# A change to a kernel

A Trainium2 kernel in raw Bass. Each change is traced through the code before it is run; then its result is given, and at the end why.

## The inputs

The reference program's inputs, by name, type and shape:

~~~text
x: float32 [12500, 32]
src: int32 [412500]
dst: int32 [412500]
edge_type_86: int32 [412500]
L0_gnn_attn_w: float32 [64]
L1_gnn_weight: float32 [16, 32, 32]
L1_gnn_w_comp: float32 [86, 16]
L1_gnn_self_loop_weight: float32 [32, 32]
L1_gnn_A1_w: float32 [32, 32]
L1_gnn_A1_b: float32 [32]
L1_gnn_A2_w: float32 [32, 32]
L1_gnn_A2_b: float32 [32]
L1_gnn_rel_emb: float32 [86, 32]
~~~

## The kernel

This version passes the check below. Parts that the changes do not touch are left out, as marked.

~~~python
from contextlib import ExitStack
import concourse.bass as bass
from concourse import mybir
fp32 = mybir.dt.float32
bf16 = mybir.dt.bfloat16
fp16 = mybir.dt.float16
fp32r = mybir.dt.float32r
u32 = mybir.dt.uint32
ALU = mybir.AluOpType
ACT = mybir.ActivationFunctionType
AX = mybir.AxisListType
P = 128
N, D, E = 12500, 32, 412500
RELS, BASES = 86, 16
J = 98
NP = P * J
K = 62
GROUPS = 52
T = K * GROUPS
EP = P * T
EB = 512
NEB = EP // EB
SB = 14
SH = SB // 2
# ... lines 25 to 27 left out
KT = T - GROUPS1 * K1
NE = 2
KG = K1 - NE
NB = 4
QUADS = GROUPS // NB
F0 = D + 1
W0 = D + 2
R8 = 8
NS = 16
RP = -(-RELS // R8)
SLOTS = RP * R8
X1 = R8
Y = D + 1
M1 = X1 + Y
W1 = M1 + R8 * D
STORED = (RP - 1) * W1 + M1 + (RELS - (RP - 1) * R8) * D
S1 = Y + 1
CN = S1 + SLOTS
CHUNKS = 7
TB = 3
JQ = J // CHUNKS
WC = RELS * D + CN
PB = 512 // D
BIG = 1.0e38
FAR = 4.0e6
SLOPE = 0.01
S0, H0 = 0, 1
PC, BATCH, PARTS0, PARTS1 = 18, 4, 2, 3
AHEAD0 = 6
KP = K - PC
LOWS, HIGHS, TALL = 8, 13, 2
FP = D + 1
COLS0 = (GROUPS - NB) * PC
BATCHES0 = COLS0 // BATCH
HT = HIGHS + HIGHS % 2
TAIL0 = 6
EPS = 1e-5
assert 2 * (GROUPS - NB + 1) == J and PB == 2 * R8 and CN % 2 == 0 and GROUPS1 % 2 == 0 and 0 < KT < K1
assert J == LOWS * (HIGHS - 1) + TALL and COLS0 % BATCH == 0 and 2 * BATCH <= PC - AHEAD0 + 1 and HIGHS <= NS
assert E <= EP and T * (P - 1) < E and N <= NP and EP % EB == 0 and J % SB == 0
class Order:
    def __init__(self, engine, sem):
        self.engine, self.sem, self.count = engine, sem, 0
    def done(self, ins):
        ins.then_inc(self.sem, 1)
        self.count += 1
        self.engine.wait_ge(self.sem, self.count)
def build(nc, x, src, dst, etype, attn_w, weight, w_comp, self_w, a1_w, a1_b, a2_w, a2_b, rel_emb, out):
    def dram(name, shape, dt=fp32):
        return nc.dram_tensor(name, shape, dt, kind="Internal").ap()
    src_d = dram("src_padded", (EP, 1), u32)
# ... lines 79 to 82 left out
    end_d = dram("end_of_partition", (1 + P,))
    feat0_d = dram("layer0_rows", (NP, F0))
    sdst_d = dram("dst_scores", (NP, 1))
    z0_d = dram("dst_score_at_starts", (EP, 1))
# ... lines 87 to 89 left out
    z1_d = dram("y_in_h_at_starts", (EP, Y))
    codes_d = dram("codes_of_built", (P, 3 * GROUPS1 * NE), fp16)
    r1_d = dram("layer1_scans", (EP, 2 * D))
    with ExitStack() as ctx:
        def sb(name, shape, dt=fp32):
            return ctx.enter_context(nc.sbuf_tensor(name, shape, dt))
        def rounded(name, shape, of, at):
            return nc.alloc_sbuf_tensor_at(name, shape, fp32r, offset=nc.lookup_mloc(of).addr + 4 * at)
        def sem(name):
            return ctx.enter_context(nc.semaphore(name))
# ... lines 100 to 104 left out
        ZW = K * Y // 2 + 1
# ... lines 106 to 138 left out
        ylast = sb("last_y_in_h", [P, Y])
        code_u = sb("code_u", [P, PC], u32)
        high_u = sb("high_u", [P, PC], u32)
        code = sb("code", [P, 2, PC], fp16)
        identh = sb("identity_h", [P, P], fp16)
        lowid_u = sb("low_id_u", [P, LOWS], u32)
        lowid = sb("low_id", [P, LOWS])
        rel_u = sb("slot_u", [P, NS], u32)
        slots = sb("slot", [P, NS])
        neglow = sb("minus_low_id", [P, LOWS])
        unit = one[:, 12:13]
        rel = sb("relation_of_edge", [P, 2, K1], u32)
# ... lines 151 to 154 left out
        LOW = 25800
        AW = LOW + T
        arena = sb("arena", [P, AW])
        sdst_e = arena[:, LOW:AW]
        def view(at, shape, dt=None):
            n = 1
            for s in shape:
                n *= s
            assert at + n <= AW
            v = arena[:, at:at + n]
            if dt is not None:
                v = v.bitcast(dt)
                shape = shape[:-1] + [shape[-1] * (2 if dt == bf16 else 1)]
            if len(shape) == 2:
                v = v.rearrange("p (a b) -> p a b", b=shape[1])
            if len(shape) == 3:
                v = v.rearrange("p (a b c) -> p a b c", b=shape[1], c=shape[2])
            return v
        place_at = [0]
        def take(shape, dt=None):
            v = view(place_at[0], shape, dt)
            n = 1
            for size in shape:
                n *= size
            place_at[0] += n
            return v
        srci, eti, dsti, dstf = (view(i * T, [T], dt) for i, dt in enumerate((u32, u32, u32, None)))
        samples = view(4 * T, [NEB])
        junk = sdst_e[:, 0:T]
        coded = sdst_e[:, 2400:2400 + 3 * GROUPS1 * NE // 2 + 1].bitcast(fp16)[:, 0:3 * GROUPS1 * NE]
        coded_n, coded_h = (coded[:, i * GROUPS1 * NE:(i + 1) * GROUPS1 * NE] for i in range(2))
        coded_r = coded[:, 2 * GROUPS1 * NE:3 * GROUPS1 * NE].rearrange("p (g e) -> p g e", e=NE)
        blocks = view(0, [SB, EB])
        le = view(SB * EB, [SH, EB])
        par = view(4 * T + NEB, [T], u32)
        sq0 = sdst_e[:, 0:J * D].rearrange("p (j c) -> p j c", c=D)
        rowi = eti
        z0 = view(0, [T])
        place_at[0] = 0
        g0_from_top = view(LOW - NB * K * F0, [NB, K, F0])
        g0 = [g0_from_top[:, NB - 1 - b, :, :] for b in range(NB)]
        feat0 = agg[:, :, :].rearrange("p j c -> p (j c)")[:, 0:J * F0].rearrange("p (j c) -> p j c", c=F0)
        r0 = take([K, W0])
        r0t = take([D + 1, K + 1])
# ... lines 199 to 204 left out
        m0 = take([2, K + 1])
        place_at[0] = -(-place_at[0] // 8) * 8
        onehot = [rounded(f"onehot{i}", [P, LOWS, BATCH * P], arena, place_at[0] + i * LOWS * BATCH * P)
                  for i in range(2)]
        place_at[0] += 2 * LOWS * BATCH * P
        HEAD = TALL * FP * HT + (TAIL0 - TALL) * FP * (HIGHS - 1)
        TAILS = (LOWS - TAIL0) * FP * (HIGHS - 1)
        heads = [rounded("part_high", [P, HEAD], shared, 0), rounded("part_low", [P, HEAD], h, 0)]
        tails = [rounded(f"part_tail{i}", [P, TAILS], arena, place_at[0] + i * TAILS) for i in range(PARTS0)]
        place_at[0] += PARTS0 * TAILS
        assert place_at[0] <= LOW - NB * K * F0 and HEAD <= WC and HEAD <= J * D and TAILS % 8 == 0
        def part_tall(i):
            return heads[i][:, 0:TALL * FP * HT].rearrange("p (a c b) -> p a c b", a=TALL, c=FP)
        def part_wide(i):
            return heads[i][:, TALL * FP * HT:HEAD].rearrange("p (a c b) -> p a c b", a=TAIL0 - TALL, c=FP)
        def part_tail(i):
            return tails[i][:, :].rearrange("p (a c b) -> p a c b", a=LOWS - TAIL0, c=FP)
        def part_of_low(i, a):
            if a < TALL:
                return part_tall(i)[:, a, :, :]
            if a < TAIL0:
                return part_wide(i)[:, a - TALL, :, :]
            return part_tail(i)[:, a - TAIL0, :, :]
        spare0 = agg[:, :, :].rearrange("p j c -> p (j c)")
        picked = [spare0[:, i * HIGHS * FP:(i + 1) * HIGHS * FP].rearrange("p (c a) -> p c a", c=FP) for i in range(2)]
        spare0 = spare0[:, 2 * HIGHS * FP:]
        high0 = [spare0[:, i * PC * HIGHS:(i + 1) * PC * HIGHS].rearrange("p (k a) -> p k a", a=HIGHS) for i in range(2)]
        spare0 = spare0[:, 2 * PC * HIGHS:]
        ct = spare0[:, 0:3 * P]
        cy, cn, cd, cf = (spare0[:, lo * P:hi * P] for lo, hi in ((3, 4), (4, 5), (5, 7), (7, 8)))
        tab = agg[:, :, :].rearrange("p j c -> p (j c)")[:, 0:J * F0].rearrange("p (j c) -> p j c", c=F0)
        tb = view(0, [TB, RP, W1])
        place_at[0] = TB * RP * W1
        hsp = take([J + 1, P], bf16)
        hT = take([TB, P], bf16)
        of_built = take([3 * GROUPS1 * NE // 2 + 1]).bitcast(fp16)
        code_n, high_n, code_r = (of_built[:, i * GROUPS1 * NE:(i + 1) * GROUPS1 * NE].rearrange(
            "p (g e) -> p g e", e=NE) for i in range(3))
        table1 = [take([J, D // 2], bf16)]
        centered = zeros[:, 0:JQ * D].rearrange("p (j c) -> p j c", c=D)
        squares = zeros[:, JQ * D:2 * JQ * D].rearrange("p (j c) -> p j c", c=D)
        place_at[0] = 0
        g1 = take([2, K1, W1])
        at, tiles = 0, []
        for a, b in ((K1, Y), (K1, 2 * D), (D, K1 + 1), (Y, K1 + 1), (D, KT + 1), (Y, KT + 1)):
            tiles.append(shared[:, at:at + a * b].rearrange("p (a b) -> p a b", b=b))
            at += a * b
        z1, r1, r1t, contx, r1t_tail, contx_tail = tiles
        after_tiles = at
        lg = take([K1])
# ... lines 255 to 257 left out
        LW = Y + R8
        pr = spare[:, 0:K1 * LW].rearrange("p (k c) -> p k c", c=LW)
        ct1 = spare[:, K1 * LW:K1 * LW + 2 * P]
        cn1 = spare[:, K1 * LW + 2 * P:K1 * LW + 3 * P]
        sums1 = view(0, [J, 2 * D])
        place_at[0] = 0
        def part(region, shape, dt=None):
            n, at = shape[-1], place_at[0]
            if len(shape) == 2:
                n *= shape[0]
            if dt is not None:
                n //= 2
            place_at[0] += n
            v = region[:, at:at + n]
            v = v if dt is None else v.bitcast(dt)
            return v if len(shape) == 1 else v.rearrange("p (a b) -> p a b", b=shape[1])
        built = agg[:, :, :].rearrange("p j c -> p (j c)")
        wbas = part(built, [BASES * D])[0:D, :]
# ... lines 276 to 284 left out
        high1 = part(built, [NE, NS])
        place_at[0] = K1 * LW + 3 * P
        table1.append(part(spare, [J, D], bf16))
        place_at[0] = after_tiles
        table1.append(part(shared, [J, D], bf16))
        onehot1 = part(shared, [LOWS, NE * P], bf16)
        xTs = view(J * 2 * D, [2, JQ * P])[0:D, :, :]
        ps = ctx.enter_context(nc.psum_tensor("ps", [P, 8, 512], fp32))
        counted = ps[:, 6:8, :].rearrange("p b c -> p (b c)")[:, 0:NEB]
# ... lines 294 to 298 left out
        b0t = by_column[:, 0:D * (K + 1)].rearrange("p (c k) -> p c k", k=K + 1)
        assert D * (K + 1) <= 4 * 512
        codes = ps[:, 4, 0:BATCH * P // 2].bitcast(fp16)
        neg0p, slope0 = (ps[:, 5, i * K:(i + 1) * K] for i in range(2))
        sum0 = ps[:, 5, 2 * K:3 * K + 1]
# ... lines 304 to 315 left out
        found1 = [ps[:, i, 0:HIGHS * D] for i in (2, 4, 5)[0:NE]]
        codes_n = ps[:, 3, 0:NE * P // 2].bitcast(fp16)
        codes_r = ps[:, 3, NE * P // 2:NE * P].bitcast(fp16)
        xTp = ps[0:D, 3, 0:P]
        coefp = ps[:, 3, P:P + NE * (BASES + Y)].rearrange("p (e c) -> p e c", c=BASES + Y)
# ... lines 321 to 348 left out
        s_var = sem("s_var")
        s_std = sem("s_std")
        s_sdst = sem("s_sdst")
        s_sdst_d = sem("s_sdst_d")
        s_feat0 = sem("s_feat0")
        s_feat0_d = sem("s_feat0_d")
        s_zero_d = sem("s_zero_d")
        s_zero1_d = sem("s_zero1_d")
        s_z0_d = sem("s_z0_d")
        s_z0 = sem("s_z0")
        s_z0p = sem("s_z0p")
        s_y0init = sem("s_y0init")
        s_idx_first = sem("s_idx_first")
        s_idx0 = [sem(f"s_idx0_{i}") for i in range(NB)]
        s_g0 = [sem(f"s_g0_{i}") for i in range(NB)]
        s_g0_free = sem("s_g0_free")
        s_tab = sem("s_tab")
        s_parts0 = sem("s_parts0")
        s_code = sem("s_code")
        s_codes = sem("s_codes")
        s_onehot = sem("s_onehot")
        s_found = sem("s_found")
        s_picked = sem("s_picked")
        s_d0 = sem("s_d0")
        s_x0 = sem("s_x0")
        s_sde = sem("s_sde")
        s_scan0 = sem("s_scan0")
        s_r0 = sem("s_r0")
        s_r0_d = [sem(f"s_r0_d{i}") for i in range(NB)]
        s_r0_free = sem("s_r0_free")
        s_cin = sem("s_cin")
        s_ct = sem("s_ct")
        s_cd = sem("s_cd")
        s_cx = sem("s_cx")
        s_cback = sem("s_cback")
        s_cb = sem("s_cb")
        s_crow = sem("s_crow")
        s_ce = sem("s_ce")
        s_cex = sem("s_cex")
        s_cfix = sem("s_cfix")
        s_cfix_d = sem("s_cfix_d")
        s_src_d = sem("s_src_d")
        s_wparts = sem("s_wparts")
# ... lines 392 to 444 left out
        STEP = 2 * TB
        ready = [0] + list(range(TB + 1, J - 1, STEP)) + [J]
        PARTS = len(ready) - 1
        part_of = [q for q in range(PARTS) for _ in range(ready[q], ready[q + 1])]
        cols = [0] + [r - 1 for r in ready[1:-1]] + [J]
        assert all(c % TB == 0 for c in cols[:-1]) and max(b - a for a, b in zip(ready, ready[1:])) <= JQ
        AHEAD = 2 * JQ
        ZEROED = 16 * (GROUPS + J // 2)
        INDEX, START = 10, 10
# ... lines 454 to 457 left out
        def sums_landed(q):
            return 16 * (ready[q + 1] - ready[q] + JQ)
        def edges(ap, lo, hi):
            return ap[lo * T:hi * T].rearrange("(p t) -> p t", t=T)
        def nodes(ap, lo, hi):
            return ap[lo * J:hi * J, :].rearrange("(p j) c -> p j c", j=J)
        def flat(ap):
            return ap.rearrange("p c k -> p (c k)")
        def by_edge(ap):
            return ap[:, :, 1:].rearrange("p c k -> p k c")
        def spread(ap, shape):
            return ap.unsqueeze(len(ap.shape)).to_broadcast(shape)
        block = ctx.enter_context(nc.Block())
        @block.sync
# ... lines 472 to 480 left out
            def load_edges(tile, ap, landed):
                ap = ap.bitcast(u32)
                for lo, hi in cuts:
                    sp.dma_start(tile[lo:hi, :], edges(ap, lo, hi)).then_inc(landed, 16)
                sp.dma_start(tile[whole:P, 0:e_rest],
                             ap[whole * T:E].rearrange("(p t) -> p t", p=1)).then_inc(landed, 16)
# ... lines 487 to 549 left out
            def store0(b, g, turn):
                sp.wait_ge(s_r0, g + 1)
                if g + NB < GROUPS:
                    sp.dma_start(idx[:, b, :], src_c[:, bass.ds((g + NB) * K, K)]).then_inc(s_idx0[b], 16)
                sp.dma_start(r0_c[:, bass.ds(g * K, K), :], r0).then_inc(s_r0_d[b], 16)
                sp.wait_ge(s_r0_d[b], 16 * turn)
                sp.sem_inc(s_r0_free, 1)
                sp.dma_start(z1_h[:, bass.ds(g * 2, 2), :], zeros[:, 0:K * Y // 2].unsqueeze(1).to_broadcast([P, 2, K * Y // 2])) \
                    .then_inc(s_zero1_d, 16)
            t_j = table_d.rearrange("(p j r) c -> p j (r c)", j=J, r=RP)
            def clear_unused(g):
                sp.dma_start(t_j[:, bass.ds(g * 2, 2), STORED:RP * W1],
                             zeros[:, 0:RP * W1 - STORED].unsqueeze(1).to_broadcast([P, 2, RP * W1 - STORED])) \
                    .then_inc(s_zero1_d, 16)
# ... lines 564 to 574 left out
            def store_table(b, n):
                sp.wait_ge(s_ev_act, 6 * n + 12)
                sp.wait_ge(s_ev_dve, 3 * n + 6)
                sp.dma_start(t_j[:, bass.ds(n, 1), 0:STORED].rearrange("p a c -> p (a c)"),
                             tb[:, b, :, :].rearrange("p r c -> p (r c)")[:, 0:STORED]).then_inc(s_tb[b], 16)
# ... lines 580 to 600 left out
            def load1(at, k=K1):
                sp.dma_start(z1[:, 0:k, :], z1_c[:, bass.ds(at, k), :]).then_inc(s_z1, 16)
            def load_rel(b, at, k=K1):
                sp.dma_start(rel[:, b, 0:k], rel_c[:, bass.ds(at, k)]).then_inc(s_rel[b], 16)
            def store1(b, g, turn, k=K1):
                sp.wait_ge(s_r1, g + 1)
                sp.dma_start(r1_c[:, bass.ds(g * K1, k), :], r1[:, 0:k, :]).then_inc(s_r1_d[b], 16)
                sp.wait_ge(s_r1_d[b], 16 * turn)
                sp.sem_inc(s_r1_free, 1)
# ... lines 610 to 651 left out
        def _(pool):
            def gather(tile, table, index, done):
                pool.indirect_dma_start(tile, None, table, bass.IndirectOffsetOnAxis(ap=index, axis=0)) \
                    .then_inc(done, 16)
            pool.iota(nid_u[:, :], [[1, J]], base=0, channel_multiplier=J).then_inc(s_pool_init, 1)
            pool.iota(cbase_u[:, :], [[0, 1]], base=0, channel_multiplier=T).then_inc(s_pool_init, 1)
            pool.iota(rel_u[:, :], [[1, NS]], base=0, channel_multiplier=0).then_inc(s_pool_init, 1)
            pool.iota(lowid_u[:, :], [[P, LOWS]], base=0, channel_multiplier=1).then_inc(s_pool_init, 1)
            pool.memset(ident[:, :], 0.0).then_inc(s_pool_init, 1)
            pool.wait_ge(s_pool_init, 5)
# ... lines 662 to 664 left out
            def first0(b, lo=0, hi=K):
                pool.wait_ge(s_idx_first, 1)
                for k in range(lo, hi):
                    gather(g0[b][:, k, :], feat0_d, idx[:, b, k:k + 1], s_g0[b])
# ... lines 669 to 676 left out
            for j in range(J):
                if j % SH == 0 and j >= SB:
                    pool.wait_ge(s_blk_used, j // SH - 1)
                gather(blocks[:, j % SB, :], dst_b, kblk[:, j:j + 1], s_blk[j // SH % 2])
# ... lines 681 to 683 left out
            def score_at_start(j):
                pool.indirect_dma_start(z0_d, bass.IndirectOffsetOnAxis(ap=scat[:, j:j + 1], axis=0),
                                        small[:, j:j + 1], None, bounds_check=EP - 1, oob_is_err=False) \
                    .then_inc(s_z0_d, 16)
# ... lines 688 to 701 left out
            def fix(rows, width, all_stored, groups, turn):
                pool.wait_ge(all_stored, groups + 1)
                gather(crow[:, 0:width], rows, cedge_u[:, 0:1], s_crow)
                pool.wait_ge(s_cfix, turn)
                pool.indirect_dma_start(rows, bass.IndirectOffsetOnAxis(ap=cedge_u[:, 0:1], axis=0),
                                        cfix[:, 0:width], None).then_inc(s_cfix_d, 16)
                pool.wait_ge(s_cfix_d, 16 * turn)
# ... lines 709 to 720 left out
            for b in range(2):
                pool.wait_ge(s_idx1[b], 16)
                pool.wait_ge(s_g1_free, b + 1)
                for k in range(KG):
                    if b == 0 and k == TB * RP:
                        pool.wait_ge(s_table1, 1)
                    gather(g1[:, b, k, :], table_d, idx[:, b, k:k + 1], s_g1[b])
# ... lines 728 to 745 left out
        def _(act):
# ... lines 747 to 750 left out
                act.wait_ge(s_var, i + 1)
                act.activation(rstd[:, at], small[:, at], ACT.Sqrt).then_inc(s_std, 1)
            act.wait_ge(s_in, 8 * 16)
            act.activation(dstf, dsti, ACT.Copy).then_inc(s_dstf, 1)
            act.wait_ge(s_pool_init, 6)
            act.activation(identb[:, :], ident[:, :], ACT.Copy).then_inc(s_identb, 1)
            act.wait_ge(s_wps, 1)
            per = 5
            for q in range(0, D, per):
                n = min(per, D - q)
                act.activation(wall[0:D, 0:RELS * D].rearrange("i (r o) -> i o r", o=D)[:, q:q + n, :],
                               ps[0:D, q // per, 0:n * RELS].rearrange("i (o r) -> i o r", r=RELS),
                               ACT.Copy).then_inc(s_wrel, 1)
            act.activation(wall[:, RELS * D:RELS * D + Y], ps[0:D + 1, 6, 3 * RELS:3 * RELS + Y], ACT.Copy)
            act.activation(wall[:, RELS * D + S1:RELS * D + S1 + RELS], ps[0:D + 1, 6, 2 * RELS:3 * RELS], ACT.Copy).then_inc(s_wrel, 1)
            act.wait_ge(s_wrel, 8)
            act.wait_ge(s_w, 112)
            act.activation(rest, wall[:, :], ACT.Copy).then_inc(s_wrel, 1)
            act.wait_ge(s_wparts, 1)
            act.wait_ge(s_z0, 16)
            act.activation(z0p, z0, ACT.Copy).then_inc(s_z0p, 1)
            def soft0(g, u):
                b = u % 2
                act.wait_ge(s_d0, g + 1)
                act.activation(x0b, d0[:, K:2 * K], ACT.Exp)
                act.activation(x0x[:, :, 1:K + 1], d0[:, 0:K].unsqueeze(1).to_broadcast([P, D + 1, K]), ACT.Exp) \
                    .then_inc(s_x0, 1)
                act.wait_ge(s_r0_free, g + 1)
                act.activation(r0[:, :, D + 1], m0[:, b, 1:K + 1], ACT.Copy)
                act.wait_ge(s_scan0, g + 1)
                act.activation(r0[:, :, 0:D + 1], by_edge(r0t), ACT.Copy).then_inc(s_r0, 1)
            for it in range(0, QUADS - 1):
                for u in range(NB):
                    soft0(NB * it + u, u)
            for u in range(NB):
                soft0(GROUPS - NB + u, u)
            act.wait_ge(s_cd, 1)
            act.activation(cd[0:D + 1, :], cd[0:D + 1, :], ACT.Exp).then_inc(s_cx, 1)
            act.wait_ge(s_ce, 1)
            act.activation(one[:, 9:11], one[:, 9:11], ACT.Exp).then_inc(s_cex, 1)
            def root(c):
                at = slice(ready[c], ready[c + 1])
                act.wait_ge(s_sqrt_in, 1 + c)
                act.activation(rstd[:, at], small[:, at], ACT.Sqrt).then_inc(s_sqrt, 1)
            root(0)
            act.sem_inc(s_ev_act, 6)
            def take_transposed(b):
                act.activation(hT[:, b, :], ps[:, 7, 0:2 * P], ACT.Copy).then_inc(s_hT, 1)
            act.wait_ge(s_tp, 1)
            take_transposed(0)
            def slot(n, b):
                act.wait_ge(s_tp, n + 2)
                act.wait_ge(s_pnode, n + 1)
                take_transposed((b + 1) % TB)
                act.wait_ge(s_tb_free, n + 1)
                for q in (0, 2, 4):
                    act.wait_ge(s_pbank, 6 * n + q + 1)
                    act.activation(tb[:, b, 2 * q:2 * q + 2, M1:W1], ps[:, q, :].rearrange("p (r c) -> p r c", r=2),
                                   ACT.Copy).then_inc(s_ev_act, 1)
                act.wait_ge(s_pnode, n + 2)
                act.activation(tb[:, b, :, X1:X1 + D], h[:, bass.ds(n, 1), :].to_broadcast([P, RP, D]),
                               ACT.Copy).then_inc(s_ev_act, 1)
                act.activation(tb[:, b, :, 0:X1], ps[:, 6, S1:CN].rearrange("p (r a) -> p r a", a=R8),
                               ACT.Copy).then_inc(s_ev_act, 1)
                act.activation(yhat[:, bass.ds(n, 1), :].rearrange("p a c -> p (a c)"), ps[:, 6, 0:Y],
                               ACT.Copy).then_inc(s_ev_act, 1)
            for c in range(PARTS):
                if c == 1:
# ... lines 819 to 827 left out
            def relation(b, turn, k=K1):
                act.wait_ge(s_rel[b], 16 * turn)
                act.activation(relp[b][:, 0:k], rel[:, b, 0:k], ACT.Copy)
            def y_starts(g, k=K1, same=contx, y=zp):
                act.activation(same[:, :, 1:], cont[:, bass.ds(g * K1, k)].unsqueeze(1).to_broadcast([P, Y, k]),
                               ACT.Copy)
                act.activation(y[:, :, 0], ylast[:, :], ACT.Copy)
                act.wait_ge(s_z1, 16 * (g + 1))
                act.activation(by_edge(y), z1[:, 0:k, :], ACT.Copy).then_inc(s_zp, 1)
            def flat_e(ap):
                return ap.rearrange("p e c -> p (e c)")
            def choose(g):
                act.wait_ge(s_spelled, g + 1)
                if g > 0:
                    act.wait_ge(s_found1, NE * g)
                for a in range(LOWS):
                    act.activation(onehot1[:, a, :], codes_n, ACT.Square, bias=neglow[:, a:a + 1])
                act.activation(flat_e(which_r), codes_r[0:RELS, :], ACT.Square, bias=neglow[0:RELS, 0:1]).then_inc(s_hot, 1)
                act.wait_ge(s_hot, 2 * g + 1)
                act.activation(onehot1, onehot1, ACT.Relu, scale=-1.0, bias=unit)
                act.activation(flat_e(which_r), flat_e(which_r), ACT.Relu, scale=-1.0, bias=unit[0:RELS, :]).then_inc(s_hot, 1)
            def fill(g):
                for e in range(NE):
                    act.wait_ge(s_turned, NE * g + e + 1)
                    if NE * g + e > 0:
                        act.wait_ge(s_based, NE * g + e)
                    act.activation(xT, xTp, ACT.Copy).then_inc(s_xT, 1)
                act.wait_ge(s_based, NE * (g + 1))
                if g > 0:
                    act.wait_ge(s_built, g)
                act.activation(coef, coefp, ACT.Copy).then_inc(s_fill, 1)
            def edges1(g, b, turn, k=K1, scanned=r1t, k_next=K1, same=contx, y=zp):
                if g + 1 < GROUPS1:
# ... lines 861 to 863 left out
                act.wait_ge(s_r1_free, g + 1)
                act.activation(r1[:, 0:k, D:2 * D], g1[:, b, 0:k, X1:X1 + D], ACT.Copy).then_inc(s_self, 1)
                if turn is not None:
                    relation(1 - b, turn, k_next)
# ... lines 868 to 870 left out
                if turn is not None:
                    y_starts(g + 1, k_next, same, y)
                act.activation(r1[:, 0:k, 0:D], by_edge(scanned), ACT.Copy).then_inc(s_r1, 1)
            act.wait_ge(s_yl, 1)
            act.wait_ge(s_tb_free, J + TB - 1)
            relation(0, 1)
            y_starts(0)
            act.wait_ge(s_relw, 1)
            act.activation(wrel[:, BASES:BASES + Y], relp1, ACT.Copy).then_inc(s_wrel1, 1)
            choose(0)
            fill(0)
# ... lines 882 to 885 left out
            edges1(GROUPS1 - 1, 1, PAIRS1 + 1, k_next=KT, same=contx_tail, y=zp_tail)
            edges1(GROUPS1, 0, None, KT, r1t_tail)
            for q in range(J // JQ):
                act.wait_ge(s_xlast, q + 1)
                if q > 1:
                    act.wait_ge(s_curr, q - 1)
                act.activation(xTs[:, q % 2, :], xTsp, ACT.Copy).then_inc(s_xlastT, 1)
        @block.tensor
        def _(pe):
            pe.wait_ge(s_w, 112)
            pe.wait_ge(s_kblk, 1)
            bas = basis.rearrange("b (i o) -> b i o", o=D)
            for q in range(D):
                nc.tensor.matmul(ps[0:D, q // 5, q % 5 * RELS:(q % 5 + 1) * RELS], bas[:, :, q], comp_t[:, :],
                                 start=True, stop=True)
            nc.tensor.matmul(ps[0:D + 1, 6, 3 * RELS:3 * RELS + Y], a2b[:, :], a1b[:, :], start=True, stop=True)
            nc.tensor.matmul(ps[0:D + 1, 6, 2 * RELS:3 * RELS], a1b[:, :], rel_t[:, :], start=True, stop=True) \
                .then_inc(s_wps, 1)
            pe.wait_ge(s_pool_init, 6)
            def spell(n):
                pe.wait_ge(s_code, (n * BATCH + BATCH - 1) // PC + 1)
                for c in range(BATCH):
                    g, i = divmod(n * BATCH + c, PC)
                    ins = nc.tensor.transpose(codes[:, c * P:(c + 1) * P],
                                              code[:, g % 2, i:i + 1].to_broadcast([P, P]), identh[:, :])
                ins.then_inc(s_codes, 1)
            def find(col):
                n, c = col // BATCH, col % BATCH
                if col >= 2:
                    pe.wait_ge(s_picked, col - 1)
                for a in range(LOWS):
                    wide = HT if a < TALL else HIGHS - 1
                    for i in range(PARTS0):
                        ins = nc.tensor.matmul(found[col % 2][:, :, 0:wide], onehot[n % 2][:, a, c * P:(c + 1) * P],
                                               part_of_low(i, a), start=a == 0 and i == 0,
                                               stop=a == LOWS - 1 and i == PARTS0 - 1)
                ins.then_inc(s_found, 1)
            pe.wait_ge(s_wrel, 8)
            pe.wait_ge(s_parts0, 1)
            spell(0)
            for n in range(BATCHES0):
                pe.wait_ge(s_onehot, n + 1)
                if n + 1 < BATCHES0:
                    spell(n + 1)
                for c in range(BATCH):
                    find(n * BATCH + c)
            pe.wait_ge(s_cin, 1)
            for i in range(3):
                ins = nc.tensor.transpose(ps[0:D + 1, 0, i * P:(i + 1) * P], cin[:, i, :], ident[:, :])
            ins.then_inc(s_ct, 1)
            pe.wait_ge(s_cback, 1)
            nc.tensor.transpose(ps[:, 1, 0:D + 1], cn[0:D + 1, :], ident[0:D + 1, 0:D + 1])
            nc.tensor.transpose(ps[:, 1, D + 1:2 * D + 2], cy[0:D + 1, :], ident[0:D + 1, 0:D + 1]) \
                .then_inc(s_cb, 1)
            pe.wait_ge(s_h1, 1)
            pe.wait_ge(s_identb, 1)
            pe.wait_ge(s_wplaced, 9 * 16)
            def transpose_slot(n):
                parts = hsp[:, bass.ds(n, 1), :].rearrange("p a c -> p (a c)")
                for i in range(2):
                    ins = nc.tensor.matmul(ps[:, 7, i * P:(i + 1) * P], parts[:, i * P:(i + 1) * P], identb[:, :],
                                           start=True, stop=True)
                ins.then_inc(s_tp, 1)
            transpose_slot(0)
            pe.nop(nofuse=True).then_inc(s_pnode, 1)
            def slot(n, b):
                pe.wait_ge(s_hT, n + 1)
                pe.nop(nofuse=True)
# ... lines 954 to 978 left out
            def base(g):
# ... lines 980 to 984 left out
                for e in range(NE):
                    ins = nc.tensor.transpose(codes_r[:, e * P:(e + 1) * P],
                                              code_r[:, g, e:e + 1].to_broadcast([P, P]), identh[:, :])
                ins.then_inc(s_spelled, 1)
                pe.wait_ge(s_hot, 2 * g + 2)
                if g > 0:
                    pe.wait_ge(s_built, g)
                for e in range(NE):
                    for a in range(LOWS):
                        wide = HIGHS if a < TALL else HIGHS - 1
                        for i in range(PARTS1):
                            rows = table1[i][:, a:a + LOWS * (wide - 1) + 1:LOWS, :]
                            ins = nc.tensor.matmul(found1[e][:, 0:wide * D], onehot1[:, a, e * P:(e + 1) * P], rows,
                                                   start=a == 0 and i == 0, stop=a == LOWS - 1 and i == PARTS1 - 1)
                    ins.then_inc(s_found1, 1)
                for e in range(NE):
                    pe.wait_ge(s_xrow, NE * g + e + 1)
# ... lines 1002 to 1015 left out
            for i in range(2):
                ins = nc.tensor.transpose(ps[0:D, 0, i * P:(i + 1) * P], cin[:, i, 0:D], ident[:, :])
            ins.then_inc(s_ct, 1)
            pe.wait_ge(s_cback, 2)
            nc.tensor.transpose(ps[:, 1, 0:D], cn1[0:D, :], ident[0:D, 0:D]).then_inc(s_cb, 1)
            for q in range(J // JQ):
# ... lines 1022 to 1024 left out
                for j in range(JQ):
                    ins = nc.tensor.transpose(xTsp[:, j * P:(j + 1) * P], sums1[:, q * JQ + j, D:2 * D], ident[:, :])
                ins.then_inc(s_xlast, 1)
                pe.wait_ge(s_xlastT, q + 1)
                if q > 1:
                    pe.wait_ge(s_out, q - 1)
                for j in range(JQ):
                    ins = nc.tensor.matmul(selfp[q % 2][:, j, :], xTs[:, q % 2, j * P:(j + 1) * P], wself, start=True,
                                           stop=True)
                ins.then_inc(s_curr, 1)
        @block.vector
        def _(v):
# ... lines 1037 to 1051 left out
            v.tensor_copy(nid[:, :], nid_u[:, :])
            v.tensor_copy(lowid[:, :], lowid_u[:, :])
            done(v.tensor_copy(cbase, cbase_u[:, :]))
            roots = [0]
# ... lines 1056 to 1085 left out
            v.tensor_copy(idx[:, :, :].rearrange("p b k -> p (b k)"), srci[:, 0:NB * K]).then_inc(s_idx_first, 1)
            def weighted(half):
                w = wattn[:, half * D:(half + 1) * D].unsqueeze(1).to_broadcast([P, J, D])
                done(v.tensor_tensor(sq0, h0, w, ALU.mult))
# ... lines 1090 to 1099 left out
            def built_of(ap):
                return ap[:, 0:GROUPS1 * K1].rearrange("p (g k) -> p g k", k=K1)[:, :, KG:K1]
            v.tensor_copy(coded_r, built_of(eti))
            done(v.memset(built_of(par), 0))
# ... lines 1104 to 1112 left out
            done(v.tensor_copy(n_of.bitcast(u32), r_of))
            done(v.tensor_scalar(a_of.bitcast(u32), n_of.bitcast(u32), LOWS - 1, None, ALU.bitwise_and))
            done(v.tensor_scalar(n_of.bitcast(u32), n_of.bitcast(u32), 3, None, ALU.logical_shift_right))
            v.tensor_copy(coded_h, n_of.bitcast(u32))
            v.scalar_tensor_tensor(out=coded_n, in0=a_of.bitcast(u32), scalar=float(P), in1=q_of, op0=ALU.mult,
                                   op1=ALU.add)
            v.memset(unit, 1.0)
            v.tensor_scalar(neglow[:, :], lowid[:, :], -1.0, None, ALU.mult).then_inc(s_coded, 1)
            v.wait_ge(s_coded, 1)
            done(v.tensor_copy(nidp, nid[:, :]))
# ... lines 1123 to 1129 left out
            v.wait_ge(s_dstf, 1)
            v.tensor_tensor(cont[:, 1:T], dstf[:, 1:T], dstf[:, 0:T - 1], ALU.is_equal)
            v.wait_ge(s_codes_d, 16)
            done(v.tensor_scalar(junk, dstf, dstf[:, 0:1], None, ALU.is_equal, ALU.add, accum_out=cnt))
            v.wait_ge(s_prev, 16)
            done(v.tensor_tensor(cont[:, 0:1], dstf[:, 0:1], prev, ALU.is_equal))
            v.tensor_scalar(full, cnt, float(T), None, ALU.is_equal)
            done(v.tensor_tensor(cedge, cbase, cnt, ALU.add))
            v.tensor_tensor(thr, full, cont[:, 0:1], ALU.mult)
            done(v.tensor_scalar(cedge_u[:, :], cedge, -1.0, None, ALU.add))
            for q in range(J // SH):
                v.wait_ge(s_blk[q % 2], 16 * SH * (q // 2 + 1))
                at, half = slice(q * SH, (q + 1) * SH), q % 2 * SH
                v.tensor_tensor(le, blocks[:, half:half + SH, :], spread(nidp[:, at], [P, SH, EB]), ALU.is_le) \
                    .then_inc(s_blk_used, 1)
                v.wait_ge(s_blk_used, q + 1)
# ... lines 1146 to 1149 left out
            def starts(at):
                done(v.tensor_tensor(nonempty[:, at], start[:, at], end[:, at], ALU.is_lt))
                done(v.tensor_scalar(kcnt[:, at], nonempty[:, at], -FAR, FAR, ALU.mult, ALU.add))
                v.tensor_tensor(scat[:, at], start[:, at], kcnt[:, at], ALU.add).then_inc(s_nodeidx, 1)
# ... lines 1154 to 1175 left out
            def landed0(g):
                return 16 * (K + KP * (g // NB))
            def scores0(g):
                u, b, at = g % NB, g % 2, bass.ds(g * K, K)
# ... lines 1180 to 1192 left out
            def weigh0(g):
                v.wait_ge(s_x0, g + 1)
                v.tensor_tensor(by_edge(b0t), g0[g % NB][:, :, H0:H0 + D], spread(x0b, [P, K, D]), ALU.mult) \
                    .then_inc(s_g0_free, 1)
                v.wait_ge(s_g0_free, g + 3)
            def scan0(g):
                if g > 0:
                    v.wait_ge(s_r0, g)
                v.tensor_tensor_scan(r0t[:, D, :], x0x[:, D, :], sum0, 0.0, ALU.mult, ALU.add)
                v.tensor_tensor_scan(flat(r0t[:, 0:D, :]), flat(x0x[:, 0:D, :]), flat(b0t), 0.0, ALU.mult, ALU.add) \
                    .then_inc(s_scan0, 1)
                v.wait_ge(s_scan0, g + 1)
            def take_codes(g):
                v.wait_ge(s_idx0[g % NB], 16 * (g // NB))
                of = idx[:, g % NB, KP:K]
                done(v.tensor_scalar(code_u[:, :], of, LOWS * P - 1, None, ALU.bitwise_and))
                v.tensor_copy(code[:, g % 2, :], code_u[:, :]).then_inc(s_code, 1)
                done(v.tensor_scalar(high_u[:, :], of, 10, None, ALU.logical_shift_right))
                done(v.tensor_tensor(high0[g % 2], spread(high_u[:, :], [P, PC, HIGHS]),
                                     slots[:, 0:HIGHS].unsqueeze(1).to_broadcast([P, PC, HIGHS]), ALU.is_equal))
            def mark(n, lows):
                v.wait_ge(s_codes, n + 1)
                for a in lows:
                    ins = v.tensor_scalar(onehot[n % 2][:, a, :], codes, lowid[:, a:a + 1], None, ALU.is_equal)
                if lows[-1] == LOWS - 1:
                    ins.then_inc(s_onehot, 1)
            def pick(g, i):
                col = (g - NB) * PC + i
                v.wait_ge(s_found, col + 1)
                v.tensor_tensor(picked[col % 2], found[col % 2][:, :, 0:HIGHS],
                                high0[g % 2][:, i, :].unsqueeze(1).to_broadcast([P, FP, HIGHS]),
                                ALU.mult).then_inc(s_picked, 1)
                v.wait_ge(s_picked, col + 1)
                done(v.tensor_reduce(g0[g % NB][:, KP + i, 0:FP], picked[col % 2],
                                     AX.X, ALU.add))
            scores0(0)
            weigh0(0)
            scan0(0)
            v.wait_ge(s_tab, 16)
            tab_low = tab[:, 0:LOWS * (HIGHS - 1), 0:FP].rearrange("p (b a) c -> p a c b", a=LOWS)
            tab_tall = tab[:, 0:LOWS * (HIGHS - 1), 0:FP].rearrange("p (b a) c -> p a c b", a=LOWS)[:, 0:TALL, :, :]
            tab_last = tab[:, LOWS * (HIGHS - 1):J, 0:FP]
            for i in range(PARTS0):
                corner = part_tall(i)[:, :, :, HIGHS - 1]
                pieces = ((part_tall(i)[:, :, :, 0:HIGHS - 1], tab_tall), (part_wide(i), tab_low[:, TALL:TAIL0, :, :]),
                          (part_tail(i), tab_low[:, TAIL0:LOWS, :, :]), (corner, tab_last))
                done(v.tensor_copy(part_tall(i)[:, :, :, HIGHS], zeros[:, 0:TALL * FP].rearrange("p (a c) -> p a c", a=TALL)))
                for to, of in pieces:
                    ins = v.tensor_copy(to, of)
                done(ins)
                if i < PARTS0 - 1:
                    for to, of in pieces:
                        ins = v.tensor_tensor(of, of, to.bitcast(fp32), ALU.subtract)
                    done(ins)
            v.tensor_copy(identh[:, :], ident[:, :]).then_inc(s_parts0, 1)
            take_codes(NB)
            mark(0, range(LOWS))
            per = LOWS // BATCH
            for g in range(1, GROUPS):
                to = g + NB - 1
                more = to < GROUPS
                scores0(g)
                for i in range(PC if more else 0):
                    n, c = divmod((to - NB) * PC + i, BATCH)
                    if i == AHEAD0 and to + 1 < GROUPS:
                        take_codes(to + 1)
                    if n + 1 < BATCHES0:
                        mark(n + 1, range(c * per, (c + 1) * per))
                    pick(to, i)
                    if i == 0:
                        weigh0(g)
                    if i == 1:
                        scan0(g)
                if not more:
                    weigh0(g)
                    scan0(g)
            F, C = D + 1, P - 1
            v.tensor_copy(cin[:, 0, :], r0t[:, :, K])
            v.tensor_copy(cin[:, 1, :], m0[:, 1, K:K + 1].to_broadcast([P, F]))
            v.tensor_scalar(cin[:, 2, :], thr.to_broadcast([P, F]), BIG, -BIG, ALU.mult, ALU.add).then_inc(s_cin, 1)
            v.tensor_scalar(cneg, cont[:, 0:1], BIG, -BIG, ALU.mult, ALU.add)
            v.memset(cd[0:F, :], 0.0)
            v.memset(cy[0:F, 0:1], -BIG)
            v.memset(cn[0:F, 0:1], 0.0)
            v.wait_ge(s_ct, 1)
            done(v.tensor_copy(ct[0:F, :], ps[0:F, 0, 0:3 * P]))
            sums, maxs, negs = (ct[0:F, i * P:i * P + C] for i in range(3))
            done(v.tensor_tensor_scan(cy[0:F, 1:P], negs, maxs, -BIG, ALU.add, ALU.max))
# ... lines 1281 to 1302 left out
            def finish(q):
# ... lines 1304 to 1312 left out
                blocks8 = hsp[:, at, :].rearrange("p j (a c) -> p j a c", c=D)
                def place(first, copies, part):
                    return v.tensor_copy(blocks8[:, :, first:first + copies, :],
                                         part.unsqueeze(2).to_broadcast([P, count, copies, D]))
                done(place(0, 3, h[:, at, :]))
# ... lines 1318 to 1325 left out
            def slot(n, b):
                v.wait_ge(s_tb_free, n + 1)
                for q in (1, 3, 5):
                    wide = min(PB, RELS - q * PB) * D
                    v.wait_ge(s_pbank, 6 * n + q + 1)
                    if wide == PB * D:
                        to, of = tb[:, b, 2 * q:2 * q + 2, M1:W1], ps[:, q, :].rearrange("p (r c) -> p r c", r=2)
                    else:
                        to, of = tb[:, b, 2 * q, M1:M1 + wide], ps[:, q, 0:wide]
                    v.tensor_copy(to, of).then_inc(s_ev_dve, 1)
# ... lines 1336 to 1365 left out
            def masks(g):
                done(v.tensor_tensor(high1[:, :, 0:HIGHS], slots[:, 0:HIGHS].unsqueeze(1).to_broadcast([P, NE, HIGHS]),
                                     spread(high_n[:, g, :], [P, NE, HIGHS]), ALU.is_equal))
            def pick_row(g, e):
                v.wait_ge(s_found1, NE * g + e + 1)
                done(v.tensor_tensor(picked1, found1[e].rearrange("p (a c) -> p a c", c=D),
                                     spread(high1[:, e, 0:HIGHS], [P, HIGHS, D]), ALU.mult))
                v.tensor_reduce(g1[:, g % 2, KG + e, X1:X1 + D], picked1.rearrange("p a c -> p c a"), AX.X, ALU.add) \
                    .then_inc(s_xrow, 1)
                v.wait_ge(s_xrow, NE * g + e + 1)
            def build_rows(g):
                v.wait_ge(s_fill, g + 1)
                done(v.tensor_tensor(by_rel, g1[:, g % 2, KG:K1, X1:M1], coef[:, :, BASES:BASES + Y], ALU.mult))
                v.tensor_reduce(g1[:, g % 2, KG:K1, 0], by_rel, AX.X, ALU.add)
                for e in range(NE):
                    done(v.tensor_tensor(by_base, based[e].rearrange("p (o b) -> p o b", b=BASES),
                                         coef[:, e, 0:BASES].unsqueeze(1).to_broadcast([P, D, BASES]), ALU.mult))
                    ins = v.tensor_reduce(g1[:, g % 2, KG + e, M1:M1 + D], by_base, AX.X, ALU.add)
                    if e < NE - 1:
                        done(ins)
                ins.then_inc(s_built, 1)
                v.wait_ge(s_built, g + 1)
            def messages(g, b, landed, k=K1, y=zp, same=contx, scanned=r1t):
# ... lines 1389 to 1454 left out
INPUTS = ["x", "src", "dst", "edge_type_86", "L0_gnn_attn_w", "L1_gnn_weight", "L1_gnn_w_comp",
          "L1_gnn_self_loop_weight", "L1_gnn_A1_w", "L1_gnn_A1_b", "L1_gnn_A2_w", "L1_gnn_A2_b", "L1_gnn_rel_emb"]
def kernel(**inputs):
# ... lines 1458 to 1462 left out
    for name in INPUTS:
        a = np.ascontiguousarray(inputs[name])
        arrays[f"in_{name}"] = a
        args.append(nc.dram_tensor(f"in_{name}", a.shape, mybir.dt.from_np(a.dtype), kind="ExternalInput").ap())
    args.append(nc.dram_tensor("out_0", (N, D), fp32, kind="ExternalOutput").ap())
# ... lines 1468 to 1471 left out
~~~

## The check

Each version is built for the chip and then run in the instruction-level simulator with its race detector on. The run must end, and the outputs must be finite and agree with the reference within bounds. A version can fail by a data race, a semaphore race, a deadlock, NaN or inf, wrong values, a read of memory that it has not written, or a refusal by the build. The simulator fills memory that was never written with NaN and refuses most reads of bytes that still belong to an earlier tile.

## Change 1, to the kernel above

~~~diff
--- before.py
+++ after.py
@@ -54,6 +54,7 @@
 S0, H0 = 0, 1
 PC, BATCH, PARTS0, PARTS1 = 18, 4, 2, 3
 AHEAD0 = 6
+LOWS_H = 4
 KP = K - PC
 LOWS, HIGHS, TALL = 8, 13, 2
 FP = D + 1
@@ -230,6 +231,11 @@
         spare0 = spare0[:, 2 * HIGHS * FP:]
         high0 = [spare0[:, i * PC * HIGHS:(i + 1) * PC * HIGHS].rearrange("p (k a) -> p k a", a=HIGHS) for i in range(2)]
         spare0 = spare0[:, 2 * PC * HIGHS:]
+        codes_s = [spare0[:, i * BATCH * P // 2:(i + 1) * BATCH * P // 2].bitcast(fp16) for i in range(2)]
+        spare0 = spare0[:, BATCH * P:]
+        marked = [view(place_at[0], [LOWS_H, BATCH * P // 2], bf16),
+                  spare0[:, 0:LOWS_H * BATCH * P // 2].bitcast(bf16).rearrange("p (a k) -> p a k", a=LOWS_H)]
+        assert place_at[0] + LOWS_H * BATCH * P // 2 <= LOW - NB * K * F0
         ct = spare0[:, 0:3 * P]
         cy, cn, cd, cf = (spare0[:, lo * P:hi * P] for lo, hi in ((3, 4), (4, 5), (5, 7), (7, 8)))
         tab = agg[:, :, :].rearrange("p j c -> p (j c)")[:, 0:J * F0].rearrange("p (j c) -> p j c", c=F0)
@@ -367,6 +373,8 @@
         s_code = sem("s_code")
         s_codes = sem("s_codes")
         s_onehot = sem("s_onehot")
+        s_marked = sem("s_marked")
+        s_codes_s = sem("s_codes_s")
         s_found = sem("s_found")
         s_picked = sem("s_picked")
         s_d0 = sem("s_d0")
@@ -769,16 +777,44 @@
             act.wait_ge(s_wparts, 1)
             act.wait_ge(s_z0, 16)
             act.activation(z0p, z0, ACT.Copy).then_inc(s_z0p, 1)
+            def keep_codes(n):
+                if n >= BATCHES0:
+                    return
+                act.wait_ge(s_codes, n + 1)
+                if n >= 2:
+                    act.wait_ge(s_marked, 2 * (n - 1))
+                act.activation(codes_s[n % 2], codes, ACT.Copy).then_inc(s_codes_s, 1)
+            def round_marks(n):
+                if n >= 2:
+                    act.wait_ge(s_found, BATCH * (n - 1))
+                for half in range(2):
+                    act.wait_ge(s_marked, 2 * n + half + 1)
+                    act.activation(onehot[n % 2][:, half * LOWS_H:(half + 1) * LOWS_H, :], marked[half], ACT.Copy) \
+                        .then_inc(s_onehot, 1)
+            def batches_begun(g):
+                return [n for n in range(BATCHES0 - 1) if (g - 1) * PC <= n * BATCH < g * PC]
             def soft0(g, u):
                 b = u % 2
+                begun = batches_begun(g)
+                first = sum(n * BATCH + 1 < (g - 1) * PC + AHEAD0 for n in begun)
                 act.wait_ge(s_d0, g + 1)
                 act.activation(x0b, d0[:, K:2 * K], ACT.Exp)
                 act.activation(x0x[:, :, 1:K + 1], d0[:, 0:K].unsqueeze(1).to_broadcast([P, D + 1, K]), ACT.Exp) \
                     .then_inc(s_x0, 1)
+                for n in begun[:first]:
+                    keep_codes(n + 2)
+                    round_marks(n + 1)
                 act.wait_ge(s_r0_free, g + 1)
                 act.activation(r0[:, :, D + 1], m0[:, b, 1:K + 1], ACT.Copy)
                 act.wait_ge(s_scan0, g + 1)
                 act.activation(r0[:, :, 0:D + 1], by_edge(r0t), ACT.Copy).then_inc(s_r0, 1)
+                if g == 0:
+                    keep_codes(0)
+                    keep_codes(1)
+                    round_marks(0)
+                for n in begun[first:]:
+                    keep_codes(n + 2)
+                    round_marks(n + 1)
             for it in range(0, QUADS - 1):
                 for u in range(NB):
                     soft0(NB * it + u, u)
@@ -904,6 +940,8 @@
             pe.wait_ge(s_pool_init, 6)
             def spell(n):
                 pe.wait_ge(s_code, (n * BATCH + BATCH - 1) // PC + 1)
+                if n >= 1:
+                    pe.wait_ge(s_codes_s, n)
                 for c in range(BATCH):
                     g, i = divmod(n * BATCH + c, PC)
                     ins = nc.tensor.transpose(codes[:, c * P:(c + 1) * P],
@@ -923,12 +961,13 @@
             pe.wait_ge(s_wrel, 8)
             pe.wait_ge(s_parts0, 1)
             spell(0)
+            spell(1)
             for n in range(BATCHES0):
-                pe.wait_ge(s_onehot, n + 1)
-                if n + 1 < BATCHES0:
-                    spell(n + 1)
+                pe.wait_ge(s_onehot, 2 * (n + 1))
                 for c in range(BATCH):
                     find(n * BATCH + c)
+                    if c == 0 and n + 2 < BATCHES0:
+                        spell(n + 2)
             pe.wait_ge(s_cin, 1)
             for i in range(3):
                 ins = nc.tensor.transpose(ps[0:D + 1, 0, i * P:(i + 1) * P], cin[:, i, :], ident[:, :])
@@ -1211,11 +1250,14 @@
                 done(v.tensor_tensor(high0[g % 2], spread(high_u[:, :], [P, PC, HIGHS]),
                                      slots[:, 0:HIGHS].unsqueeze(1).to_broadcast([P, PC, HIGHS]), ALU.is_equal))
             def mark(n, lows):
-                v.wait_ge(s_codes, n + 1)
+                half = lows[0] // LOWS_H
+                v.wait_ge(s_codes_s, n + 1)
+                if n >= 1 and lows[0] % LOWS_H == 0:
+                    v.wait_ge(s_onehot, 2 * (n - 1) + half + 1)
                 for a in lows:
-                    ins = v.tensor_scalar(onehot[n % 2][:, a, :], codes, lowid[:, a:a + 1], None, ALU.is_equal)
-                if lows[-1] == LOWS - 1:
-                    ins.then_inc(s_onehot, 1)
+                    ins = v.tensor_scalar(marked[half][:, a % LOWS_H, :], codes_s[n % 2], lowid[:, a:a + 1], None, ALU.is_equal)
+                if lows[-1] % LOWS_H == LOWS_H - 1:
+                    ins.then_inc(s_marked, 1)
             def pick(g, i):
                 col = (g - NB) * PC + i
                 v.wait_ge(s_found, col + 1)
@@ -1246,8 +1288,9 @@
                     done(ins)
             v.tensor_copy(identh[:, :], ident[:, :]).then_inc(s_parts0, 1)
             take_codes(NB)
-            mark(0, range(LOWS))
-            per = LOWS // BATCH
+            for half in range(2):
+                mark(0, range(half * LOWS_H, (half + 1) * LOWS_H))
+            per = 2 * LOWS // BATCH
             for g in range(1, GROUPS):
                 to = g + NB - 1
                 more = to < GROUPS
@@ -1256,7 +1299,7 @@
                     n, c = divmod((to - NB) * PC + i, BATCH)
                     if i == AHEAD0 and to + 1 < GROUPS:
                         take_codes(to + 1)
-                    if n + 1 < BATCHES0:
+                    if c < 2 and n + 1 < BATCHES0:
                         mark(n + 1, range(c * per, (c + 1) * per))
                     pick(to, i)
                     if i == 0:
~~~

### Trace

1. The diff, in order.
 - Constant `LOWS_H = 4`.
 - `codes_s` (two fp16 tiles) and `marked[1]` (bf16) are cut out of `spare0` in `agg`. `marked[0]` lies in the arena at `place_at[0]`, with an assert. `ct` and its neighbours move up.
 - Semaphores `s_marked` and `s_codes_s`.
 - ScalarE gains `keep_codes`, `round_marks` and `batches_begun`, called inside `soft0`.
 - TensorE: `spell` waits on `s_codes_s`; `spell(1)` is issued early; the loop waits `2 * (n + 1)`; `spell(n + 2)` follows the first `find` of a batch.
 - VectorE: `mark` reads `codes_s` and writes `marked`; it runs in two halves at c = 0 and 1, with `per` = 4.

2. Space in `agg`. `picked` takes 2·13·33 = 858 words, `high0` 2·18·13 = 468, `codes_s` 2·256 = 512, so `marked[1]` spans 1838..2862. `tab` already needs 98·33 = 3234 words of `agg`, so it fits. `spare0` is not advanced past `marked[1]`, so `ct`..`cf` (1024 words) cover those same bytes. The first such write is `v.memset(cd[0:F, :], 0.0)`, after the last `pick`. That pick waited for `s_found` 864, which follows `s_onehot` 432, which follows ScalarE's last read of `marked[1]`. Ordered.

3. Do the new tiles overwrite `tab` too early? ScalarE's first `codes_s` write waits `s_codes` ≥ 1. `spell(0)` comes after `s_parts0`, which VectorE raises after `done(ins)` on the pieces that read `tab`. Closed.

4. Space in the arena. `view(..., bf16)` takes 4·256 = 1024 words and gives [4, 512], which is right. The limit is 25800 − 8184 = 17616. Visible takes: `r0` 2108, `r0t` 2079, `m0` 126, `onehot` 8192, tails 1584, total 14089. That leaves 2503 words beside the new 1024 for lines 199-204. A 33 × 63 `x0x` would be 2079 of them. The total cannot be formed; the assert guards it at build, so this stays a small risk. Older data there, such as `par` (words 13702..16926), already lies in part under the tails that the old layout wrote, and VectorE reaches `mark(0, ...)` much later.

5. Operand legality. `codes_s[n % 2], codes` is a ScalarE fp16 read of PSUM, which the Trainium skill allows at element alignment, with output in SBUF. Values reach 1023, exact in fp16. `marked` holds 0 and 1 in bf16, exact. ScalarE copies them into the fp32r `onehot` as [P, 4, 512] on both sides. No GpSimd or DMA touches PSUM.

6. PSUM bank 4. The writer is `spell`; the reader is now ScalarE instead of VectorE. `spell(n)` waits `s_codes_s` ≥ n, that is, batch n−1 is copied out; `keep_codes(n)` waits `s_codes` ≥ n+1. So the two alternate strictly. Could another ScalarE or VectorE operand share bank 4? In the earlier version `spell(n+1)` was free to run beside `scores0` and `soft0`, so any such operand would already have collided. While `soft0` runs, the other printed bank users are 0-3 (`b0t`) and 5 (`sum0`). Closed as far as printed.

7. Start. VectorE does `scores0(0)`, `scan0(0)`, the parts and `take_codes(4)`. The last waits `s_idx0[0]`, loaded by `store0` after `s_r0` ≥ 1. ScalarE raises `s_r0` before `keep_codes(0)`, so no cycle. `spell(0)` gives `s_codes` 1; `keep_codes(0)` gives `s_codes_s` 1; `spell(1)` proceeds; both halves of `mark(0)` give `s_marked` 2. `keep_codes(1)` needs `s_codes` 2. `round_marks(0)` gives `s_onehot` 2 and `find(0)` runs. `spell(2)` needs `s_codes_s` 2, present.

8. Trip g = 1. `batches_begun(1)` is n = 0..4; `first` counts 4n+1 < 6, so 2. VectorE at i = 0: `mark(1, 0..3)` needs `s_codes_s` 2 and `s_onehot` 1, both present; pick 0; `weigh0(1)` needs `s_x0` 2, which ScalarE raises before `begun[:first]`. ScalarE then runs keep 2, round 1, keep 3, round 2. Round 2 needs `s_marked` 6, reached at i = 4 and 5, before `take_codes(5)` at i = 6. Keep 3 needs `s_codes` 4, from `spell(3)` after `find(4)`, which needs `s_onehot` 4 (round 1) and `s_picked` 3. All are available. Then ScalarE meets `s_scan0` 2 (raised at i = 1), raises `s_r0` 2, and `store0` loads the index that `take_codes(5)` wants.
 Afterwards keep 4 needs `spell(4)`, which waits `s_code` ≥ 19//18+1 = 2, raised at i = 6. TensorE sits there after `find(8)`, while VectorE needs only cols 0..5 to reach i = 6. No cycle.

9. A middle trip, with base = (g−1)·18, which is even. A batch starts at base or base+2. Both marks of a batch fall at 4n and 4n+1; since base and 4n are even, they never straddle groups. Early batches have 4n < base+5, and `keep_codes(n+2)` needs columns up to 4n+11 < base+16, in the current group's codes. `spell(n+2)` reaches the next group only when 4n ≥ base+7, after column base+5 is found. The last early wait, `mark` at 4n+1 < base+6, precedes `take_codes`. The batches left for after `s_r0` need VectorE only within the same trip; its next need of ScalarE is `s_x0` at `weigh0(g+1)`, after `pick(to+1, 0)`, whose rounding is also in the previous batches. Closed.

10. Overwrites.
 - `codes_s[n % 2]`: `act.wait_ge(s_marked, 2 * (n - 1))` covers both halves of batch n−2.
 - `marked[half]`: `s_onehot` ≥ 2(n−1)+half+1 is that half of batch n−1 copied out.
 - `onehot[n % 2]`: `s_found` ≥ 4(n−1) is batch n−2 fully found. The skill's engine page says matmuls complete in program order, so the count on the last one covers the others.
 - `code[:, g % 2]`, rewritten at i = 6: VectorE has waited `s_codes_s` for a batch beyond base−1, so its old columns are transposed.

11. Semaphores. `s_onehot` and `s_codes_s` are raised only by ScalarE, `s_marked` only by VectorE; each count is monotonic on one queue and no clear appears. The inc on the last `tensor_scalar` of a half covers the earlier ones, since the skill calls the VectorE queue strict FIFO. Exp and Copy share a table set, so no functional issue arises.

12. End. BATCHES0 = 216. The last begun n is 214 (column 856, trip g = 48): `keep_codes(216)` returns, `round_marks(215)` brings `s_onehot` to 432, and `find` covers 860..863. `spell(n + 2)` stops at 215. For g ≥ 49 `begun` is empty. VectorE's last mark is batch 215 at n = 214. Counts agree. `scores0` is left out; its waits cannot be checked, though nothing it visibly needs moved except ScalarE's later `soft0`.

13. Weighing. No data or semaphore race and no cycle follows from the printed lines. What remains open is the arena assert with lines 199-204 unseen. The riskiest access is ScalarE's in-stream `round_marks` ahead of `s_r0`, closed by `first = sum(n * BATCH + 1 < (g - 1) * PC + AHEAD0 for n in begun)`. The forecast is that the version passes.

Verdict before the run: it passes the check (chance of passing: 80 in 100).

### Result

The version passed the check.

## Why change 1 passed

A near version deadlocked:

~~~text
DeadlockException: Deadlock detected!
simulate(): machine quiescent with 48 timeline(s) still parked — deadlock:
  core 0 I-144: parked on SemWait { wait: SyncWait { sync_type: semaphore, id: 161, ant_name: Some("s_r0"), wait_mode: sem_ge_imm, wait_value: Some(3), wait_reg: None }, receive_overhead_ns: 0 }
  core 0 I-20469: parked on SemWait { wait: SyncWait { sync_type: semaphore, id: 153, ant_name: Some("s_marked"), wait_mode: sem_ge_imm, wait_value: Some(15), wait_reg: None }, receive_overhead_ns: 8 }
[cut]
~~~

From that version to this one:

~~~diff
--- before.py
+++ after.py
@@ -797,9 +797,10 @@
                 b = u % 2
                 begun = batches_begun(g)
+                first = sum(n * BATCH + 1 < (g - 1) * PC + AHEAD0 for n in begun)
                 act.wait_ge(s_d0, g + 1)
                 act.activation(x0b, d0[:, K:2 * K], ACT.Exp)
                 act.activation(x0x[:, :, 1:K + 1], d0[:, 0:K].unsqueeze(1).to_broadcast([P, D + 1, K]), ACT.Exp) \
                     .then_inc(s_x0, 1)
-                for n in begun[:2]:
+                for n in begun[:first]:
                     keep_codes(n + 2)
                     round_marks(n + 1)
@@ -812,5 +813,5 @@
                     keep_codes(1)
                     round_marks(0)
-                for n in begun[2:]:
+                for n in begun[first:]:
                     keep_codes(n + 2)
                     round_marks(n + 1)
~~~

ScalarE now rounds marks in the middle of `soft0`, before it raises `s_r0`. The danger is a rounding whose mark VectorE reaches only after `take_codes`, which itself needs that `s_r0`. The guard is `first = sum(n * BATCH + 1 < (g - 1) * PC + AHEAD0 for n in begun)`: only batches whose second mark falls before i = 6 are rounded early.

The near version took `begun[:2]`. Only `round_marks` waits for an odd `s_marked`, so 15 = 2·7 + 0 + 1 is `round_marks(7)`, from n = 6. In trip g = 2, base is 18 and `begun` is 5, 6, 7, 8; `first` is 1 (21 < 24, but 25 is not). The mark for batch 7 comes at column 24, i = 6, where `take_codes(6)` stands ahead of it. That waits for `s_idx0[2]` at 16, which `store0` loads for g = 2 only after `s_r0` reaches 3. ScalarE, held at 15, cannot raise it. The message shows both ends; the `s_r0` waiter at 3 is likely that `store0`, and VectorE's own wait is in the cut part. The rule that an in-order engine must not wait, ahead of its own signal, for work behind that signal comes from the code and the message.

On a chip. No chip run of this version is shown, and a pass in the simulator leaves that open.

The trace in hindsight. The forecast was right. Step 9 decided it: "mark at 4n+1 < base+6, precedes take_codes" is the guard, and step 13 named its line.

Two side claims are false. Step 8: "TensorE sits there after `find(8)`": `find(8)` waits for `s_picked` 7, so column 6 is picked, which follows `take_codes(5)`; `s_code` is already 2 by then. Step 9: "its next need of ScalarE is `s_x0`": in the same trip `mark` waits for `s_codes_s`; for g = 1, `mark(4, ...)` at i = 12 needs 5, from the late `keep_codes(4)`.

Step 4 (arena room, old data), step 6 (other users of bank 4) and step 12 (`scores0`) rested on left-out lines; the pass settles the assert and, for the simulator, the rest.

To carry over. When work is inserted into an engine's stream ahead of a semaphore it raises, check for each trip that everything it waits for is issued before the other engine's wait that depends on that semaphore; a fixed count can hold in the first trip and fail in the next.
